# A change to a kernel

A Trainium2 kernel in Tile for eight cores. Each change is traced through the code before it is run; then its result is given, and at the end why.

## The inputs

From the reference program:

~~~python
kernel_name = 'mk_seq_preln_d2_jaxref_r4_528761'
~~~

The reference program's inputs, by name, type and shape, before any split over the cores:

~~~text
L0_attn_x: bfloat16 [4, 2048, 256]
L0_attn_qkv_w: bfloat16 [768, 256]
L0_attn_qkv_b: bfloat16 [768]
L0_attn_proj_w: bfloat16 [256, 256]
L0_attn_proj_b: bfloat16 [256]
L0_attn_projection_matrix: bfloat16 [64, 16]
L0_ffn_ln_gamma: bfloat16 [256]
L0_ffn_ln_beta: bfloat16 [256]
L0_ffn_mu: bfloat16 [256, 16, 16]
L0_ffn_scale: bfloat16 [1]
L0_ffn_w1: bfloat16 [16, 256, 64]
L0_ffn_b1: bfloat16 [16, 64]
L0_ffn_w2: bfloat16 [16, 64, 256]
L0_ffn_b2: bfloat16 [16, 256]
L1_attn_Wq: bfloat16 [256, 256]
L1_attn_Wk: bfloat16 [256, 256]
L1_attn_Wv: bfloat16 [256, 256]
L1_attn_Wo: bfloat16 [256, 256]
L1_ffn_router_w: bfloat16 [32, 256]
L1_ffn_expert_weights: bfloat16 [32, 256, 256]
~~~

## The kernel

This version passes the check below.

~~~python
import numpy as np
import concourse.bass as bass
from concourse import mybir
from concourse.libnrt import PhysicalAddress
from concourse.kernels.custom_comms.operand import DstId, remote_transfer
from concourse.kernels.custom_comms.subchip_allgather import plan
BF = mybir.dt.bfloat16
F32 = mybir.dt.float32
U32 = mybir.dt.uint32
AF = mybir.ActivationFunctionType
ALU = mybir.AluOpType
AX = mybir.AxisListType
PSUM = bass.MemoryType.PSUM
DRAM = bass.MemoryType.DRAM
GROUPS = [list(range(8))]
def input_shard_spec():
    return {
        "L0_attn_x": (("core_a", "core_b"), None, None),
        "L1_attn_Wq": ("hbm", None),
        "L1_attn_Wk": ("hbm", None),
        "L1_attn_Wv": ("hbm", None),
    }
def _tables():
    inv = 1.0 / (np.float32(10000.0) ** (np.arange(0, 16, 2, dtype=np.float32) / np.float32(16)))
    ang = np.arange(2048, dtype=np.float32)[None, :] * inv.astype(np.float32)[:, None]
    cos = np.repeat(np.cos(ang), 2, axis=0)
    sin = np.repeat(np.sin(ang), 2, axis=0)
    cs = np.concatenate([cos, sin], 0).astype(np.float32)
    p = np.arange(128)
    misc = np.zeros((128, 128 + 128 + 8 + 34 + 32), np.float32)
    misc[:, 0:128] = np.eye(128)
    misc[:, 128:256] = (p[:, None] // 32 == p[None, :] // 32) & (p[:, None] % 16 == p[None, :] % 16)
    misc[:, 256:264] = p[:, None] // 16 == np.arange(8)[None, :]
    misc[:, 264:298] = p[:, None] // 64 == np.arange(34)[None, :] // 17
    misc[:, 298:330] = np.arange(32)[None, :]
    return cs, misc
def kernel(tc, ins, outs):
    nc = tc.nc
    V, S, P, G = nc.vector, nc.scalar, nc.tensor, nc.gpsimd
    out = outs[0]
    cs_np, misc_np = _tables()
    cs_d = nc.inline_tensor(cs_np, name="cs_tab")
    misc_d = nc.inline_tensor(misc_np, name="misc_tab")
    rank_h = nc.sync.partition_id() % 2
    def pair_send(cc, sem, src, dst):
        for arm in tc.SwitchCoreId([mybir.EngineType.Pool], n=128):
            me = plan(2, arm.node_id_4 & 1)[arm.pa.phys]
            tr = []
            for dr, w in enumerate(me.writes):
                pa = PhysicalAddress.from_phys(w.dst)
                tr.append(remote_transfer(
                    dst_ids=[DstId(rid=pa.rid, pnc=pa.pnc)], dma_engine_mask=w.engines,
                    remote_sem=sem.sem, src=src(me.rank, dr), dst=dst(me.rank)))
            cc.remote_dma_fused(tr)
    from contextlib import ExitStack
    with ExitStack() as top:
        cst = top.enter_context(tc.tile_pool(name="cst", bufs=1))
        big = top.enter_context(tc.tile_pool(name="big", bufs=1))
        drm = top.enter_context(tc.tile_pool(name="drm", bufs=2, space=DRAM))
        st12 = ExitStack()
        b1 = st12.enter_context(tc.tile_pool(name="b1", bufs=1))
        wk = st12.enter_context(tc.tile_pool(name="wk", bufs=3))
        kvp_ = big.tile([128, 2, 272], F32, name="kvpeer")
        dsp = big.tile([128, 2, 2, 257], F32, name="dsp")
        yall = big.tile([128, 2, 4, 2, 256], BF, name="yall")
        x1 = big.tile([128, 8, 256], F32, name="x1")
        V1 = big.tile([128, 16, 8, 32], BF, name="V1")
        misc = cst.tile([128, 330], F32, name="misc")
        nc.scalar.dma_start(out=misc[:], in_=misc_d[:, :])
        wA = b1.tile([128, 6, 256], BF, name="wA")
        nc.scalar.dma_start(out=wA[:], in_=ins["L0_attn_qkv_w"][:, :].rearrange("(c p) d -> p c d", p=128))
        pm8 = b1.tile([64, 8, 16], BF, name="pm8")
        nc.scalar.dma_start(out=pm8[:], in_=ins["L0_attn_projection_matrix"][:, :].unsqueeze(1).to_broadcast([64, 8, 16]))
        bqc = b1.tile([128, 6], BF, name="bqc")
        nc.scalar.dma_start(out=bqc[:], in_=ins["L0_attn_qkv_b"][:].rearrange("(c p) -> p c", p=128))
        xb = b1.tile([128, 4, 2, 256], BF, name="xb")
        xs = ins["L0_attn_x"][0, :, :]
        xv = xs.rearrange("(i h s p) d -> h i p s d", i=4, h=2, s=2, p=128)
        xv2 = xs.rearrange("(i s h p) d -> h i p s d", i=4, h=2, s=2, p=128)
        for i in range(4):
            v_ = xv2 if i == 3 else xv
            nc.sync.dma_start(out=xb[:, i], in_=v_[bass.ds(rank_h, 1), i].rearrange("o p s d -> (o p) s d"))
        wP = b1.tile([128, 2, 256], BF, name="wP")
        nc.sync.dma_start(out=wP[:], in_=ins["L0_attn_proj_w"][:, :].rearrange("(c p) d -> p c d", p=128))
        muw = b1.tile([128, 2, 256], BF, name="muw")
        nc.sync.dma_start(out=muw[:], in_=ins["L0_ffn_mu"][:, :, :].rearrange("(c p) e s -> p c (e s)", p=128))
        bpr = b1.tile([128, 256], BF, name="bpr")
        V.memset(bpr[:], 0.0)
        nc.sync.dma_start(out=bpr[0:1, :], in_=ins["L0_attn_proj_b"][:].rearrange("(o d) -> o d", o=1))
        gam = b1.tile([128, 2, 256], BF, name="gam")
        bet = b1.tile([128, 2, 256], BF, name="bet")
        for nm, dst in (("gamma", gam), ("beta", bet)):
            for s_ in range(2):
                nc.sync.dma_start(out=dst[:, s_, :], in_=ins["L0_ffn_ln_" + nm][:].partition_broadcast(128))
        scl = b1.tile([128, 1], BF, name="scl")
        nc.sync.dma_start(out=scl[:], in_=ins["L0_ffn_scale"][:].partition_broadcast(128))
        wqkv1 = b1.tile([128, 3, 256], BF, name="wqkv1")
        for c, nm in enumerate(("Wq", "Wk", "Wv")):
            nc.sync.dma_start(out=wqkv1[:, c], in_=ins["L1_attn_" + nm][:, :])
        wO = b1.tile([128, 2, 256], BF, name="wO")
        nc.sync.dma_start(out=wO[:], in_=ins["L1_attn_Wo"][:, :].rearrange("(c p) d -> p c d", p=128))
        rwn = b1.tile([32, 256], BF, name="rwn")
        nc.sync.dma_start(out=rwn[:], in_=ins["L1_ffn_router_w"][:, :])
        b1n = b1.tile([16, 64], BF, name="b1n")
        nc.sync.dma_start(out=b1n[:], in_=ins["L0_ffn_b1"][:, :])
        b2n = b1.tile([16, 256], BF, name="b2n")
        nc.sync.dma_start(out=b2n[:], in_=ins["L0_ffn_b2"][:, :])
        w1 = b1.tile([128, 2, 16, 64], BF, name="w1")
        for c in range(2):
            nc.sync.dma_start(out=w1[:, c], in_=ins["L0_ffn_w1"][:, 128 * c : 128 * c + 128, :].rearrange("e p h -> p e h"))
        w2 = b1.tile([64, 16, 256], BF, name="w2")
        nc.sync.dma_start(out=w2[:], in_=ins["L0_ffn_w2"][:, :, :].rearrange("e p d -> p e d"))
        cs = cst.tile([128, 2048], F32, name="cs")
        for j in range(4):
            nc.sync.dma_start(out=cs[32 * j : 32 * j + 32, :], in_=cs_d[:, :])
        idb = cst.tile([128, 128], BF, name="idb")
        V.tensor_copy(idb[:], misc[:, 0:128])
        dup = cst.tile([128, 128], BF, name="dup")
        G.tensor_copy(dup[:], misc[:, 128:256])
        ones = cst.tile([128, 128], BF, name="ones")
        V.memset(ones[:], 1.0)
        hm = misc[:, 256:264]
        pmask = misc[:, 264:298]
        iota = misc[:, 298:330]
        mhalf = cst.tile([128, 8], F32, name="mhalf")
        V.memset(mhalf[:], -0.5)
        G.memset(V1[:], 1.0)
        BD = b1.tile([128, 8, 64], BF, name="BD")
        WT = b1.tile([128, 2, 6, 128], BF, name="WT")
        WpT = b1.tile([128, 2, 256], BF, name="WpT")
        mun = b1.tile([128, 2, 256], BF, name="mun")
        b1T = b1.tile([64, 16], F32, name="b1T")
        b2T = b1.tile([128, 2, 16], F32, name="b2T")
        WqT = cst.tile([128, 2, 2, 128], BF, name="WqT")
        WkT = cst.tile([128, 2, 2, 128], BF, name="WkT")
        Wv1T = cst.tile([128, 2, 128], BF, name="Wv1T")
        WoT = cst.tile([128, 2, 256], BF, name="WoT")
        rwT = cst.tile([128, 2, 32], BF, name="rwT")
        def rstd(o, v, eps, scale=None):
            n = v.shape[-1]
            t = wk.tile([128, 8], F32, tag="rst", name="rst")
            if scale is None:
                V.tensor_scalar(t[:, 0:n], v, eps, None, ALU.add)
            else:
                V.tensor_scalar(t[:, 0:n], v, scale, eps, ALU.mult, ALU.add)
            G.tensor_tensor(o, t[:, 0:n], mhalf[:, 0:n], ALU.pow)
        def stats(src, mv):
            st = wk.tile([128, 6], F32, tag="st", name="bnst")
            V.bn_stats(st[:], src)
            V.bn_aggr(mv, st[:])
        def ln1(i):
            mv = wk.tile([128, 2, 2], F32, tag="mv", name="mv1")
            for s in range(2):
                stats(xb[:, i, s], mv[:, s])
            rs = wk.tile([128, 2], F32, tag="rs", name="rs1")
            rstd(rs[:], mv[:, :, 1], 1e-5)
            y = wk.tile([128, 2, 256], BF, tag="y", name="y1")
            for s in range(2):
                V.tensor_scalar(y[:, s], xb[:, i, s], mv[:, s, 0:1], rs[:, s : s + 1], ALU.subtract, ALU.mult)
            V.memset(y[:, :, 0:1], 1.0)
            return y
        ys = {0: ln1(0)}
        wS = b1.tile([128, 6, 256], BF, name="wS")
        for c in range(6):
            w0 = wk.tile([128, 1], F32, tag="w0", name="w0")
            V.tensor_copy(w0[:], wA[:, c, 0:1])
            V.tensor_scalar(wS[:, c], wA[:, c], w0[:], None, ALU.subtract)
            V.tensor_copy(wS[:, c, 0:1], bqc[:, c : c + 1])
        with tc.tile_pool(name="ps0", bufs=2, space=PSUM) as ps0:
            pmT = ps0.tile([128, 64], BF, tag="t", name="pmT", bufs=4)
            P.transpose(pmT[:], pm8[:].rearrange("p h j -> p (h j)"), idb[0:64, 0:64])
            pmS = b1.tile([128, 64], F32, name="pmS")
            S.mul(pmS[:], pmT[:], 0.25)
            V.tensor_tensor(BD[:], pmS[:].unsqueeze(1).to_broadcast([128, 8, 64]), hm.unsqueeze(2).to_broadcast([128, 8, 64]), ALU.mult)
            bd = BD[:].rearrange("p h m -> p (h m)")
            for c3 in (1, 2, 0):
                for kc in range(2):
                    t = ps0.tile([128, 2, 128], BF, tag="t", name="trp", bufs=4)
                    for c in range(2):
                        P.transpose(t[:, c], wS[:, 2 * c3 + c, 128 * kc : 128 * kc + 128], idb[:])
                    (S.copy if kc else V.tensor_copy)(WT[:, kc, 2 * c3 : 2 * c3 + 2], t[:])
        xT = b1.tile([128, 2, 1024], BF, name="xT")
        eqT = b1.tile([128, 8, 1024], BF, name="eqT")
        mq = b1.tile([128, 8, 16], F32, name="mq")
        mke = b1.tile([128, 8, 16], F32, name="mke")
        gq = b1.tile([128, 8, 16], F32, name="gq")
        kT = b1.tile([128, 2, 1024], BF, name="kT")
        qT = b1.tile([128, 2, 1024], BF, name="qT")
        kvm = b1.tile([128, 272], F32, name="kvm")
        KV = b1.tile([128, 8, 34], BF, name="KV")
        S1 = b1.tile([128, 16, 17], F32, name="S1")
        yT = b1.tile([128, 4, 2, 256], BF, name="yT")
        dsm = b1.tile([128, 2, 257], F32, name="dsm")
        ccm = tc.collective(replica_groups=GROUPS, shared_outs=[kvp_[:], dsp[:], yall[:]], sems=6, alternate_barrier_sems=True)
        cc = st12.enter_context(ccm)
        with tc.tile_pool(name="ps1", bufs=1, space=PSUM) as ps1:
            def ct(shape, dt, name):
                return ps1.tile(shape, dt, tag="c", name=name, bufs=6)
            kv = ps1.tile([128, 272], F32, tag="kv", name="kv")
            sv = ps1.tile([128, 2], F32, tag="sv", name="sv")
            for i in range(4):
                if i < 3:
                    ys[i + 1] = ln1(i + 1)
                y = ys[i]
                tp = ct([128, 2, 2, 128], BF, "tp1")
                for s in range(2):
                    for kc in range(2):
                        P.transpose(tp[:, kc, s], y[:, s, 128 * kc : 128 * kc + 128], idb[:])
                        P.matmul(sv[:, kc : kc + 1], y[:, s, 128 * kc : 128 * kc + 128], ones[:, 0:1], start=(i == 0 and s == 0 and kc == 0), stop=(i == 3 and s == 1), skip_group_check=True)
                ch = slice(256 * i, 256 * i + 256)
                S.copy(xT[:, :, ch], tp[:].rearrange("p k s q -> p k (s q)"))
                for qk, dst in ((1, kT), (0, qT)):
                    pr = ct([128, 2, 256], F32, "pr")
                    for c in range(2):
                        for kc in range(2):
                            P.matmul(pr[:, c], WT[:, kc, 2 * qk + c], xT[:, kc, ch], start=kc == 0, stop=kc == 1)
                    S.copy(dst[:, :, ch], pr[:])
                for s in range(2):
                    t = 2 * i + s
                    tk = slice(128 * t, 128 * t + 128)
                    vps = ct([128, 256], F32, "vps")
                    for kc in range(2):
                        P.matmul(vps[:], xT[:, kc, tk], WT[:, kc, 4:6].rearrange("p c o -> p (c o)"), start=kc == 0, stop=kc == 1)
                    ek = wk.tile([128, 1024], BF, tag="ek", name="ek")
                    for c in range(2):
                        cp = ct([128, 512], F32, "cp")
                        P.matmul(cp[:], kT[:, c, tk], bd, start=True, stop=True)
                        S.activation(ek[:, 512 * c : 512 * c + 512], cp[:], AF.Exp)
                    e3 = ek[:].rearrange("p (h m) -> p h m", m=64)
                    mh = wk.tile([128, 16, 32], BF, tag="mh", name="mh")
                    V.tensor_tensor(mh[:], e3[:, :, 0:32], e3[:, :, 32:64], ALU.max)
                    V.tensor_tensor(mh[:, :, 0:16], mh[:, :, 0:16], mh[:, :, 16:32], ALU.max)
                    V.tensor_reduce(mke[:, t], mh[:, :, 0:16], AX.X, ALU.max)
                    rk = wk.tile([128, 16], F32, tag="rk", name="rk")
                    V.reciprocal(rk[:], mke[:, t])
                    vh = vps[:].rearrange("p (h v) -> p h v", v=16)
                    vp = wk.tile([128, 16, 17], BF, tag="vp", name="vp")
                    G.tensor_scalar(vp[:, :, 16], rk[:], 0.125, 0.0, ALU.mult, ALU.add)
                    V.scalar_tensor_tensor(vp[:, :, 0:16], vh, 0.125, rk[:].unsqueeze(2).to_broadcast([128, 16, 16]), ALU.mult, ALU.mult)
                    for p in range(8):
                        P.matmul(kv[:, 34 * p : 34 * p + 34], ek[:, 128 * p : 128 * p + 128], vp[:, 2 * p : 2 * p + 2].rearrange("p h v -> p (h v)"), start=(t == 0 and p == 0), stop=t == 7, skip_group_check=True)
            ysb = wk.tile([128, 2, 128], BF, name="ysb", bufs=1)
            V.tensor_copy(ysb[:], sv[:].unsqueeze(2).to_broadcast([128, 2, 128]))
            svp = ct([128, 256], F32, "svp")
            for kc in range(2):
                P.matmul(svp[:], ysb[:, kc], WT[:, kc, 4:6].rearrange("p c o -> p (c o)"), start=kc == 0, stop=kc == 1)
            svs = wk.tile([128, 16, 17], F32, name="svs", bufs=1)
            V.memset(svs[:, :, 16], 1024e-6)
            S.mul(svs[:, :, 0:16], svp[:].rearrange("p (h v) -> p h v", v=16), 1e-6)
            V.tensor_tensor(kvm[:], svs[:].rearrange("p h v -> p (h v)"), kv[:], ALU.add)
            pair_send(cc, cc.sems[0], lambda r, dr: kvm[:], lambda r: kvp_[:, r])
            cc.wait_inc(cc.sems[0], 16, acquire=[kvp_[:]])
            def transp(dst, src, n_in):
                n_out = dst.shape[0]
                t = ct([128, len(src), 128], BF, "trp")
                for c, s_ in enumerate(src):
                    P.transpose(t[0:n_out, c, 0:n_in], s_, idb[0:n_in, 0:n_in])
                S.copy(dst, t[0:n_out, :, 0:n_in])
            def weights():
                musq = b1.tile([128, 2, 256], BF, name="musq")
                G.tensor_tensor(musq[:], muw[:], muw[:], ALU.mult)
                for kc in range(2):
                    transp(WpT[:, kc].rearrange("p (c o) -> p c o", c=2), [wP[:, c, 128 * kc : 128 * kc + 128] for c in range(2)], 128)
                yield
                mn = ct([128, 2], F32, "mn")
                for hf in range(2):
                    for kc in range(2):
                        P.matmul(mn[:, hf : hf + 1], musq[:, kc, 128 * hf : 128 * hf + 128], ones[:, 0:1], start=kc == 0, stop=kc == 1)
                mr = b1.tile([128, 2], F32, name="mr")
                V.tensor_scalar(mr[:], mn[:], 1e-24, None, ALU.max)
                mrr = b1.tile([128, 2], F32, name="mrr")
                G.tensor_tensor(mrr[:], mr[:], mhalf[:, 0:2], ALU.pow)
                dgh = b1.tile([128, 2, 2, 128], BF, name="dgh")
                for hf in range(2):
                    G.tensor_tensor(dgh[:, hf, 0], idb[:], mrr[:, hf : hf + 1].to_broadcast([128, 128]), ALU.mult)
                yield
                for hf in range(2):
                    V.scalar_tensor_tensor(dgh[:, hf, 1], idb[:], mrr[:, hf : hf + 1], dgh[:, hf, 0], ALU.mult, ALU.subtract)
                yield
                rb = ct([128, 2, 128], F32, "rb")
                for hf in range(2):
                    for l in range(2):
                        P.matmul(rb[:, hf], ones[:], dgh[:, hf, l], start=l == 0, stop=l == 1)
                for kc in range(2):
                    V.tensor_tensor(mun[:, kc], muw[:, kc], rb[:].rearrange("p a b -> p (a b)"), ALU.mult)
                yield
                transp(Wv1T[:], [wqkv1[:, 2, 128 * kc : 128 * kc + 128] for kc in range(2)], 128)
                for kc in range(2):
                    transp(WoT[:, kc].rearrange("p (c o) -> p c o", c=2), [wO[:, c, 128 * kc : 128 * kc + 128] for c in range(2)], 128)
                yield
                transp(b1T[:].unsqueeze(1), [b1n[:]], 16)
                transp(b2T[:], [b2n[:, 128 * kc : 128 * kc + 128] for kc in range(2)], 16)
                transp(rwT[:], [rwn[:, 128 * kc : 128 * kc + 128] for kc in range(2)], 32)
                yield
                for wi, dst in ((0, WqT), (1, WkT)):
                    t = ct([128, 2, 128], BF, "trq")
                    for kc in range(2):
                        P.transpose(t[:, kc], wqkv1[:, wi, 128 * kc : 128 * kc + 128], idb[:])
                    s3 = t[:].rearrange("p k (h i two) -> p (k h) i two", h=8, two=2)
                    dv = dst[:].rearrange("p k g (j r) -> p (k g j) r", r=32)
                    S.copy(dv[:, :, 0:16], t[:].rearrange("p k (h r) -> p (k h) r", h=8))
                    dr = dv[:, :, 16:32].rearrange("p h (i two) -> p h i two", two=2)
                    S.mul(dr[:, :, :, 0], s3[:, :, :, 1], -1.0)
                    S.copy(dr[:, :, :, 1], s3[:, :, :, 0])
                    yield
            wgen = weights()
            def finish_kv():
                kvs = b1.tile([128, 272], F32, name="kvs")
                V.tensor_tensor(kvs[:], kvp_[:, 0], kvp_[:, 1], ALU.add)
                V.tensor_tensor(KV[:], kvs[:].rearrange("p (a b) -> p a b", b=34), pmask.unsqueeze(1).to_broadcast([128, 8, 34]), ALU.mult)
                sp = ct([128, 272], F32, "sps")
                P.matmul(sp[:], ones[:], KV[:].rearrange("p a b -> p (a b)"), start=True, stop=True)
                V.tensor_copy(S1[:].rearrange("p a b -> p (a b)"), sp[:])
                V.tensor_scalar(S1[:, :, 16:17], S1[:, :, 16:17], 1.0, None, ALU.add)
            for t in range(8):
                next(wgen, None)
                if t == 4:
                    finish_kv()
                tk = slice(128 * t, 128 * t + 128)
                for c in range(2):
                    cp = ct([128, 512], F32, "cp")
                    P.matmul(cp[:], qT[:, c, tk], bd, start=True, stop=True)
                    V.tensor_reduce(mq[:, t, 8 * c : 8 * c + 8], cp[:].rearrange("p (h m) -> p h m", m=64), AX.X, ALU.max)
                for p2 in range(2):
                    p, th = (t % 4) * 2 + p2, t // 4
                    cp = ct([128, 512], F32, "cpq")
                    P.matmul(cp[:], BD[:, 2 * (p % 4) : 2 * (p % 4) + 2].rearrange("p h m -> p (h m)"), qT[:, p // 4, 512 * th : 512 * th + 512], start=True, stop=True)
                    S.activation(eqT[:, p, 512 * th : 512 * th + 512], cp[:], AF.Exp)
                if t % 4 == 3:
                    S.activation(gq[:, t - 3 : t + 1], mq[:, t - 3 : t + 1], AF.Exp)
                    G.tensor_scalar(gq[:, t - 3 : t + 1], gq[:, t - 3 : t + 1], 8e-6, 0.0, ALU.mult, ALU.add)
            xn = b1.tile([128, 8, 257], BF, name="xn")
            G.memset(xn[:, :, 256:257], 1.0)
            ET = b1.tile([128, 2, 8, 128], BF, name="ET")
            rsum = cst.tile([128, 8], F32, name="rsum")
            sclf = cst.tile([128, 1], F32, name="sclf")
            V.tensor_copy(sclf[:], scl[:])
        with tc.tile_pool(name="ps2", bufs=1, space=PSUM) as ps2:
            dps = [ps2.tile([128, 257], F32, name=f"dps{hf}") for hf in range(2)]
            def tokens_a(i):
                tmp = wk.tile([128, 2, 16, 17], F32, tag="tmp", name="tmp", bufs=2)
                for s in range(2):
                    G.tensor_tensor(tmp[:, s], S1[:], gq[:, 2 * i + s].unsqueeze(2).to_broadcast([128, 16, 17]), ALU.mult)
                nm = wk.tile([128, 2, 16, 17], F32, tag="nm", name="nm", bufs=2)
                for s in range(2):
                    t = 2 * i + s
                    op = ps2.tile([128, 272], F32, tag="o", name="op", bufs=2)
                    for p in range(8):
                        P.matmul(op[:, 34 * p : 34 * p + 34], eqT[:, p, 128 * t : 128 * t + 128], KV[:, p], start=True, stop=True)
                    V.tensor_tensor(nm[:, s], op[:].rearrange("p (h v) -> p h v", v=17), tmp[:, s], ALU.add)
                rd = wk.tile([128, 2, 16], F32, tag="rd", name="rd")
                V.reciprocal(rd[:], nm[:, :, :, 16])
                at = wk.tile([128, 2, 16, 16], BF, tag="at", name="at")
                for s in range(2):
                    V.tensor_tensor(at[:, s], nm[:, s, :, 0:16], rd[:, s].unsqueeze(2).to_broadcast([128, 16, 16]), ALU.mult)
                tp = ps2.tile([128, 2, 2, 128], BF, tag="tp", name="tp2", bufs=2)
                for s in range(2):
                    for kc in range(2):
                        P.transpose(tp[:, s, kc], at[:, s].rearrange("p h v -> p (h v)")[:, 128 * kc : 128 * kc + 128], idb[:])
                aT = wk.tile([128, 2, 2, 128], BF, tag="aT", name="aT", bufs=2)
                S.copy(aT[:], tp[:])
                pp = ps2.tile([128, 2, 256], F32, tag="pp", name="pp", bufs=2)
                for s in range(2):
                    for kc in range(2):
                        P.matmul(pp[:, s], aT[:, s, kc], WpT[:, kc], start=kc == 0, stop=False)
                    P.matmul(pp[:, s], ones[:], bpr[:], start=False, stop=True)
                V.tensor_tensor(x1[:, 2 * i : 2 * i + 2], pp[:], xb[:, i], ALU.add)
                mv = wk.tile([128, 2, 2], F32, tag="mv", name="mv2")
                for s in range(2):
                    stats(x1[:, 2 * i + s], mv[:, s])
                rs = wk.tile([128, 2], F32, tag="rs", name="rs2")
                rstd(rs[:], mv[:, :, 1], 1e-10, 1.0 + 1e-5)
                xg = wk.tile([128, 2, 256], BF, tag="xg", name="xg", bufs=2)
                for s in range(2):
                    V.tensor_scalar(xg[:, s], x1[:, 2 * i + s], mv[:, s, 0:1], rs[:, s : s + 1], ALU.subtract, ALU.mult)
                V.tensor_tensor(xg[:], xg[:], gam[:], ALU.mult)
                V.tensor_tensor(xn[:, 2 * i : 2 * i + 2, 0:256], xg[:], bet[:], ALU.add)
            def tokens_b(i):
                n2 = wk.tile([128, 2], F32, tag="n2", name="n2")
                for s in range(2):
                    sq = wk.tile([128, 256], BF, tag="sq", name="sq", bufs=2)
                    S.activation(sq[:], xn[:, 2 * i + s, 0:256], AF.Square, accum_out=n2[:, s : s + 1])
                V.tensor_scalar(n2[:], n2[:], 1e-24, None, ALU.max)
                rn = wk.tile([128, 2], F32, tag="rn", name="rn")
                G.tensor_tensor(rn[:], n2[:], mhalf[:, 0:2], ALU.pow)
                G.tensor_tensor(rn[:], rn[:], sclf[:].to_broadcast([128, 2]), ALU.mult)
                tp = ps2.tile([128, 2, 2, 128], BF, tag="tp", name="tp3", bufs=2)
                for s in range(2):
                    for kc in range(2):
                        P.transpose(tp[:, s, kc], xn[:, 2 * i + s, 128 * kc : 128 * kc + 128], idb[:])
                xnT = wk.tile([128, 2, 2, 128], BF, tag="xnT", name="xnT", bufs=2)
                S.copy(xnT[:], tp[:])
                lp = ps2.tile([128, 2, 256], F32, tag="pp", name="lp", bufs=2)
                for s in range(2):
                    for kc in range(2):
                        P.matmul(lp[:, s], xnT[:, s, kc], mun[:, kc], start=kc == 0, stop=kc == 1)
                E_ = wk.tile([128, 2, 256], BF, tag="E", name="E_", bufs=2)
                for s in range(2):
                    S.activation(E_[:, s], lp[:, s], AF.Exp, scale=rn[:, s : s + 1], accum_out=rsum[:, 2 * i + s : 2 * i + s + 1])
                return E_
            def tokens_c(i, E_):
                for s in range(2):
                    t = 2 * i + s
                    for hf in range(2):
                        P.matmul(dps[hf][:], E_[:, s, 128 * hf : 128 * hf + 128], xn[:, t], start=t == 0, stop=t == 7)
            def tokens_d(i, E_):
                tp = ps2.tile([128, 2, 2, 128], BF, tag="tp", name="tp4", bufs=2)
                for hf in range(2):
                    for s in range(2):
                        P.transpose(tp[:, hf, s], E_[:, s, 128 * hf : 128 * hf + 128], idb[:])
                S.copy(ET[:, :, 2 * i : 2 * i + 2], tp[:])
            Es = {}
            for op_ in "a0 a1 b0 a2 c0 d0 b1 a3 c1 d1 b2 c2 d2 b3 c3".split():
                i = int(op_[1])
                if op_[0] == "a":
                    tokens_a(i)
                elif op_[0] == "b":
                    Es[i] = tokens_b(i)
                elif op_[0] == "c":
                    tokens_c(i, Es[i])
                else:
                    tokens_d(i, Es[i])
            for hf in range(2):
                (S.copy if hf else V.tensor_copy)(dsm[:, hf], dps[hf][:])
            pair_send(cc, cc.sems[1], lambda r, dr: dsm[:], lambda r: dsp[:, r])
            cc.wait_inc(cc.sems[1], 16, acquire=[dsp[:]])
            tokens_d(3, Es[3])
            V.reciprocal(rsum[:], rsum[:])
            gd = wk.tile([128, 1], F32, name="gd", bufs=1)
            S.activation(gd[:], rsum[:, 7:8], AF.Gelu)
            dsum = wk.tile([128, 2, 257], F32, name="dsum", bufs=1)
            V.tensor_tensor(dsum[:], dsp[:, 0], dsp[:, 1], ALU.add)
            dr_ = wk.tile([128, 2], F32, name="dr_", bufs=1)
            V.reciprocal(dr_[:], dsum[:, :, 256])
            si = wk.tile([128, 2, 256], BF, name="si", bufs=1)
            for hf in range(2):
                V.tensor_scalar(si[:, hf], dsum[:, hf, 0:256], dr_[:, hf : hf + 1], None, ALU.mult)
            siT = wk.tile([128, 2, 256], BF, name="siT", bufs=1)
            for kc in range(2):
                tp = ps2.tile([128, 2, 128], BF, tag="tp", name="tp5", bufs=2)
                for hf in range(2):
                    P.transpose(tp[:, hf], si[:, hf, 128 * kc : 128 * kc + 128], idb[:])
                (S.copy if kc else V.tensor_copy)(siT[:, kc], tp[:].rearrange("p a b -> p (a b)"))
            hp = ps2.tile([64, 256], F32, tag="pp", name="hp", bufs=2)
            for e in range(16):
                for kc in range(2):
                    P.matmul(hp[:, 16 * e : 16 * e + 16], w1[:, kc, e], siT[:, kc, 16 * e : 16 * e + 16], start=kc == 0, stop=kc == 1)
            h1 = wk.tile([64, 16, 16], F32, name="h1", bufs=1)
            V.tensor_tensor(h1[:], hp[:].rearrange("p (e s) -> p e s", s=16), b1T[:].unsqueeze(2).to_broadcast([64, 16, 16]), ALU.add)
            hg = wk.tile([64, 256], BF, name="hg", bufs=1)
            S.activation(hg[:], h1[:].rearrange("p e s -> p (e s)"), AF.Gelu)
            so_p = ps2.tile([128, 2, 256], F32, tag="o", name="so_p", bufs=2)
            for e in range(16):
                for kc in range(2):
                    P.matmul(so_p[:, kc, 16 * e : 16 * e + 16], w2[:, e, 128 * kc : 128 * kc + 128], hg[:, 16 * e : 16 * e + 16], start=True, stop=True)
            soT = wk.tile([128, 2, 256], BF, name="soT", bufs=1)
            for kc in range(2):
                V.tensor_tensor(soT[:, kc].rearrange("p (e s) -> p e s", s=16), so_p[:, kc].rearrange("p (e s) -> p e s", s=16), b2T[:, kc].unsqueeze(2).to_broadcast([128, 16, 16]), ALU.add)
            so = wk.tile([128, 2, 256], BF, name="so", bufs=1)
            for hf in range(2):
                tp = ps2.tile([128, 2, 128], BF, tag="tp", name="tp6", bufs=2)
                for kc in range(2):
                    P.transpose(tp[:, kc], soT[:, kc, 128 * hf : 128 * hf + 128], idb[:])
                S.copy(so[:, hf], tp[:].rearrange("p a b -> p (a b)"))
            gd2 = wk.tile([128, 1], F32, name="gd2", bufs=1)
            S.activation(gd2[:], so[:, 0, 0:1], AF.Exp)
            mv = wk.tile([128, 8, 2], F32, name="mv3", bufs=1)
            rs = wk.tile([128, 8], F32, name="rs3", bufs=1)
            for i in range(4):
                for t in (2 * i, 2 * i + 1):
                    cb_ = ps2.tile([128, 256], F32, tag=("pp", "o")[t % 2], name="cmb", bufs=2)
                    for hf in range(2):
                        P.matmul(cb_[:], ET[:, hf, t], so[:, hf], start=hf == 0, stop=hf == 1)
                    V.scalar_tensor_tensor(x1[:, t], cb_[:], rsum[:, t : t + 1], x1[:, t], ALU.mult, ALU.add)
                    stats(x1[:, t], mv[:, t])
                t2 = slice(2 * i, 2 * i + 2)
                rstd(rs[:, t2], mv[:, t2, 1], 1e-5)
            for i in range(4):
                t2 = slice(2 * i, 2 * i + 2)
                tp = ps2.tile([128, 2, 2, 128], BF, tag="tp", name="tp7", bufs=2)
                y = wk.tile([128, 2, 256], BF, tag="y3", name="y3", bufs=2)
                for s in range(2):
                    t = 2 * i + s
                    V.tensor_scalar(y[:, s], x1[:, t], mv[:, t, 0:1], rs[:, t : t + 1], ALU.subtract, ALU.mult)
                    for kc in range(2):
                        P.transpose(tp[:, kc, s], y[:, s, 128 * kc : 128 * kc + 128], idb[:])
                S.copy(yT[:, i], tp[:].rearrange("p k s q -> p k (s q)"))
                pair_send(cc, cc.sems[2 + i], lambda r, dr, i=i: yT[:, i], lambda r, i=i: yall[:, r, i])
                cc.wait_inc(cc.sems[2 + i], 16, acquire=[yall[:, :, i]])
        st12.close()
        st3 = top
        wk = st3.enter_context(tc.tile_pool(name="wk3", bufs=2))
        b3 = st3.enter_context(tc.tile_pool(name="b3", bufs=1))
        psS = st3.enter_context(tc.tile_pool(name="psS", bufs=2, space=PSUM))
        psO = st3.enter_context(tc.tile_pool(name="psO", bufs=1, space=PSUM))
        psA = st3.enter_context(tc.tile_pool(name="psA", bufs=1, space=PSUM))
        psM = st3.enter_context(tc.tile_pool(name="psM", bufs=2, space=PSUM))
        pP = st3.enter_context(tc.tile_pool(name="pP", bufs=6))
        UN = [(0, 0, 512), (1, 0, 512), (2, 0, 512), (3, 0, 256), (3, 256, 256)]
        Q2 = b3.tile([128, 2, 2048], BF, name="Q2")
        K2 = b3.tile([128, 2, 2048], BF, name="K2")
        ew = b3.tile([128, 2, 32, 256], BF, name="ew")
        for c in range(2):
            for q in range(2):
                nc.sync.dma_start(out=ew[:, c, 16 * q : 16 * q + 16], in_=ins["L1_ffn_expert_weights"][16 * q : 16 * q + 16, 128 * c : 128 * c + 128, :].rearrange("e p d -> p e d"))
        oall = [b3.tile([128, 2, u[2] // 256, 128], BF, name=f"oall{k}") for k, u in enumerate(UN)]
        land = [b3.tile([128, 8, u[2] // 256, 256], BF, name=f"land{k}") for k, u in enumerate(UN)]
        cc = st3.enter_context(tc.collective(replica_groups=GROUPS, shared_outs=[o[:] for o in oall] + [l[:] for l in land], sems=10, alternate_barrier_sems=True))
        def yrhs(qi, kc):
            if qi == 3:
                return yall[:, :, qi, kc, :].rearrange("p h (s q) -> p s h q", s=2)
            return yall[:, :, qi, kc, :]
        def proj_items(qi):
            sl = slice(512 * qi, 512 * qi + 512)
            for g in range(2):
                kp = psM.tile([128, 512], F32, tag="m", name="kp")
                for kc in range(2):
                    P.matmul(kp[:], WkT[:, kc, g], yrhs(qi, kc), start=kc == 0, stop=kc == 1)
                km = wk.tile([128, 512], BF, tag="km", name="km")
                V.tensor_tensor(km[:], kp[:], cs[:, sl], ALU.mult)
                yield 500
                qp = psM.tile([128, 512], F32, tag="m", name="qp")
                for kc in range(2):
                    P.matmul(qp[:], WqT[:, kc, g], yrhs(qi, kc), start=kc == 0, stop=kc == 1)
                V.tensor_tensor(Q2[:, g, sl], qp[:], cs[:, sl], ALU.mult)
                k2 = psM.tile([128, 512], F32, tag="m", name="k2")
                P.matmul(k2[:], dup[:], km[:], start=True, stop=True)
                V.tensor_copy(K2[:, g, sl], k2[:])
                yield 750
            vp4 = psM.tile([128, 4, 128], F32, tag="m", name="vp4")
            for kb in range(4):
                h_, s_ = (kb % 2, kb // 2) if qi == 3 else (kb // 2, kb % 2)
                for kc in range(2):
                    P.matmul(vp4[:, kb], yall[:, h_, qi, kc, 128 * s_ : 128 * s_ + 128], Wv1T[:, kc], start=kc == 0, stop=kc == 1)
            V.tensor_copy(V1[:, 4 * qi : 4 * qi + 4, :, 0:16], vp4[:].rearrange("p k (h v) -> p k h v", v=16))
            yield 550
        st = {}
        def moe_prep(k):
            ci, q0, nq = UN[k]
            ns = nq // 256
            s0 = q0 // 256
            ts = [2 * ci + s0 + s for s in range(ns)]
            y4T = wk.tile([128, 2, 128 * ns], BF, tag=f"y4T{ns}", name="y4T")
            wT = wk.tile([32, 128 * ns], BF, tag=f"wT{ns}", name="wT")
            tp = psM.tile([128, ns, 2, 128], BF, tag="m", name="tp8")
            for s in range(ns):
                for kc in range(2):
                    P.transpose(tp[:, s, kc], oall[k][:, kc, s, :], idb[:])
            oT = wk.tile([128, ns, 2, 128], BF, tag="oT", name="oT")
            V.tensor_copy(oT[:], tp[:])
            yield -900
            ap_ = psM.tile([128, ns, 256], F32, tag="m", name="ap_")
            for s in range(ns):
                for kc in range(2):
                    P.matmul(ap_[:, s], oT[:, s, kc], WoT[:, kc], start=kc == 0, stop=kc == 1)
            mv = wk.tile([128, ns, 2], F32, tag="mv", name="mv4")
            V.tensor_tensor(x1[:, ts[0] : ts[0] + ns], ap_[:], x1[:, ts[0] : ts[0] + ns], ALU.add)
            for s in range(ns):
                stats(x1[:, ts[s]], mv[:, s])
            rs = wk.tile([128, ns], F32, tag="rs", name="rs4")
            rstd(rs[:], mv[:, :, 1], 1e-5)
            y = wk.tile([128, ns, 256], BF, tag="y", name="y4")
            for s in range(ns):
                V.tensor_scalar(y[:, s], x1[:, ts[s]], mv[:, s, 0:1], rs[:, s : s + 1], ALU.subtract, ALU.mult)
            yield -3600
            tp = psM.tile([128, ns, 2, 128], BF, tag="m", name="tp9")
            for s in range(ns):
                for kc in range(2):
                    P.transpose(tp[:, s, kc], y[:, s, 128 * kc : 128 * kc + 128], idb[:])
            V.tensor_copy(y4T[:].rearrange("p k (s q) -> p s k q", s=ns), tp[:])
            yield -900
            lg = psM.tile([128, ns, 32], F32, tag="m", name="lg")
            for s in range(ns):
                for kc in range(2):
                    P.matmul(lg[:, s], y4T[:, kc, 128 * s : 128 * s + 128], rwT[:, kc], start=kc == 0, stop=kc == 1)
            ls = wk.tile([128, ns, 32], F32, tag="ls", name="ls")
            V.tensor_copy(ls[:], lg[:])
            wt = wk.tile([128, ns, 32], BF, tag="wt", name="wt")
            for s in range(ns):
                m8 = wk.tile([128, 8], F32, tag="m8", name="m8")
                i8 = wk.tile([128, 8], U32, tag="i8", name="i8")
                V.max_with_indices(m8[:], i8[:], ls[:, s])
                i8f = wk.tile([128, 2], F32, tag="i8f", name="i8f")
                V.tensor_copy(i8f[:], i8[:, 0:2])
                nm1 = wk.tile([128, 1], F32, tag="nm1", name="nm1")
                V.tensor_scalar(nm1[:], m8[:, 0:1], -1.0, None, ALU.mult)
                ex = wk.tile([128, 32], F32, tag="ex", name="ex")
                sm = wk.tile([128, 1], F32, tag="sm", name="sm")
                S.activation(ex[:], ls[:, s], AF.Exp, bias=nm1[:], accum_out=sm[:])
                rsm = wk.tile([128, 1], F32, tag="rsm", name="rsm")
                V.reciprocal(rsm[:], sm[:])
                mk = wk.tile([128, 32], F32, tag="mkk", name="mkk")
                V.tensor_scalar(mk[:], iota, i8f[:, 0:1], None, ALU.is_equal)
                V.scalar_tensor_tensor(mk[:], iota, i8f[:, 1:2], mk[:], ALU.is_equal, ALU.add)
                V.scalar_tensor_tensor(wt[:, s], ex[:], rsm[:], mk[:], ALU.mult, ALU.mult)
            yield -4800
            tw = psM.tile([32, ns, 128], BF, tag="m", name="tw")
            for s in range(ns):
                P.transpose(tw[:, s], wt[:, s], idb[:])
            V.tensor_copy(wT[:], tw[:].rearrange("p s q -> p (s q)"))
            wd = drm.tile([32, 128 * ns], BF, tag=f"wd{ns}", name="wd")
            nc.sync.dma_start(out=wd[:], in_=wT[:])
            wB = pP.tile([128, 32, 128 * ns], BF, tag="wB", name="wB", bufs=2)
            for q0_, q1_ in ((0, 4), (4, 10), (10, 16), (16, 24), (24, 32)):
                nc.sync.dma_start(out=wB[:, q0_:q1_], in_=wd[q0_:q1_, :].rearrange("e t -> (e t)").partition_broadcast(128).rearrange("p (e t) -> p e t", e=q1_ - q0_))
            st[k] = (y4T, wB, ts)
            yield -6500
        def moe_main(k):
            ci, q0, nq = UN[k]
            ns = nq // 256
            y4T, wB, ts = st[k]
            ac = psA.tile([128, ns, 256], F32, tag="ac", name="ac")
            for e in range(32):
                z = pP.tile([128, 2, 128 * ns], BF, tag="z", name="z", bufs=6)
                V.tensor_tensor(z[:], y4T[:], wB[:, e].unsqueeze(1).to_broadcast([128, 2, 128 * ns]), ALU.mult)
                for s in range(ns):
                    for kc in range(2):
                        P.matmul(ac[:, s], z[:, kc, 128 * s : 128 * s + 128], ew[:, kc, e], start=(e == 0 and kc == 0 and s == 0), stop=(e == 31 and kc == 1), skip_group_check=True)
                    yield 265
            ob = wk.tile([128, ns, 256], BF, tag="obf", name="obf")
            V.tensor_tensor(ob[:], ac[:], x1[:, ts[0] : ts[0] + ns], ALU.add)
            inc = cc.remote_dma_broadcast_einops(land[k][:].rearrange("p r s d -> p r (s d)"), ob[:].rearrange("p s d -> p (s d)"), remote_sem=cc.sems[5 + k], repeat="R p f -> S p R f")
            cc.wait_inc(cc.sems[5 + k], inc, acquire=[land[k][:]])
            for b in range(4):
                base = 512 * ci + q0
                if ns == 2:
                    ov = out[b, base : base + 512, :].rearrange("(c p) d -> p c d", p=128)
                else:
                    ov = out[b, base : base + 256, :].rearrange("(c p) d -> p c d", p=128)
                (nc.sync if b % 2 else nc.scalar).dma_start(out=ov, in_=land[k][:, 2 * b : 2 * b + 2].rearrange("p h s d -> p (h s) d"))
            yield 0
        class Filler:
            def __init__(self):
                self.now = 0
                self.credit = 0
                self.pcred = 0
                self.ptot = 3 * 3050
                self.proj = []
                self.prep = []
                self.main = []
                self.done = -1
            def need(self, chunk):
                while self.proj and self.proj[0][0] <= chunk:
                    for _ in self.proj.pop(0)[1]:
                        pass
            def step_prep(self, force=False):
                if not self.prep:
                    return 0
                e = self.prep[0]
                if (UN[e[0]][2] == 512 and e[0] > self.done + 2) or (self.now < e[2] and not force):
                    return 0
                c = next(e[1], None)
                if c is None:
                    self.prep.pop(0)
                    self.main.append([e[0], moe_main(e[0]), e[2]])
                    return 1
                e[2] = max(self.now, e[2]) - c
                return 250
            def step_main(self, force=False):
                if not self.main:
                    return 0
                e = self.main[0]
                if self.now < e[2] and not force:
                    return 0
                c = next(e[1], None)
                if c is None:
                    self.done = e[0]
                    self.main.pop(0)
                    if self.main:
                        self.main[0][2] = max(self.main[0][2], self.now + 1500)
                    return 1
                return c
            def step_proj(self):
                if not self.proj:
                    return 0
                c = next(self.proj[0][1], None)
                if c is None:
                    self.proj.pop(0)
                    return 1
                return c
            def one(self):
                return self.step_prep() or self.step_main()
            def step(self, n, left):
                if self.proj:
                    self.pcred += self.ptot / 17
                    while self.proj and self.pcred > 0:
                        self.pcred -= self.step_proj()
                self.credit = min(self.credit + left, 1500)
                while self.credit > 0:
                    c = self.one()
                    if not c:
                        break
                    self.credit -= c
            def drain(self):
                while self.prep or self.main:
                    c = self.step_prep() or self.step_main()
                    if not c:
                        c = self.step_prep(True) or self.step_main(True)
                        self.now = max(self.now, self.main[0][2] if self.main else 0)
                    self.now += c
        fil = Filler()
        steps = []
        for k, (ci, q0, nq) in enumerate(UN):
            nkb = (512 * ci + q0 + nq) // 128
            npk = 512 // nq
            for g in range(2):
                for kb0 in range(0, nkb, npk):
                    steps.append((k, g, kb0, npk, nkb))
        Pt = {}
        Oc = {}
        ons = {}
        def qk(n, hp_):
            k, g, kb0, npk, nkb = steps[n]
            ci, q0, nq = UN[k]
            Q0 = 512 * ci + q0
            sp = psS.tile([128, 2, npk, nq], F32, tag="S", name="sp")
            pt = pP.tile([128, 2, npk, nq], BF, tag="P", name="pt")
            for b in range(npk):
                kb = kb0 + b
                c0 = max(0, 128 * kb - Q0)
                for jj in range(2):
                    j = 2 * hp_ + jj
                    P.matmul(sp[:, jj, b, c0:nq], K2[32 * j : 32 * j + 32, g, 128 * kb : 128 * kb + 128], Q2[32 * j : 32 * j + 32, g, Q0 + c0 : Q0 + nq], start=True, stop=True, tile_position=(32 * j, 0))
            c00 = max(0, 128 * kb0 - Q0)
            c01 = max(0, 128 * (kb0 + npk - 1) - Q0)
            if npk == 1 or c01 == c00:
                S.activation(pt[:, :, :, c00:nq], sp[:, :, :, c00:nq], AF.Exp, scale=0.25)
            else:
                for b in range(npk):
                    c0 = max(0, 128 * (kb0 + b) - Q0)
                    S.activation(pt[:, :, b, c0:nq], sp[:, :, b, c0:nq], AF.Exp, scale=0.25)
            for b in range(npk):
                c0 = 128 * (kb0 + b) - Q0
                if c0 >= 0:
                    G.affine_select(pt[:, :, b, c0 : c0 + 128], pt[:, :, b, c0 : c0 + 128], pattern=[[0, 2], [1, 128]], compare_op=ALU.is_ge, fill=0.0, base=0, channel_multiplier=-1)
            Pt[n, hp_] = pt
        def av(n):
            k, g, kb0, npk, nkb = steps[n]
            ci, q0, nq = UN[k]
            Q0 = 512 * ci + q0
            if kb0 == 0:
                Oc[k, g] = psO.tile([128, nq], F32, tag="O", name="O")
            O = Oc[k, g]
            for b in range(npk):
                kb = kb0 + b
                c0 = max(0, 128 * kb - Q0)
                for j in range(4):
                    P.matmul(O[32 * j : 32 * j + 32, c0:nq], V1[:, kb, 4 * g + j, :], Pt[n, j // 2][:, j % 2, b, c0:nq], start=kb == 0, stop=kb == nkb - 1, tile_position=(0, 32 * j))
            if kb0 + npk == nkb:
                ob = wk.tile([128, nq], BF, tag="ob", name="ob")
                V.tensor_copy(ob[:], O[:])
                return (k, g, ob)
        def fin(k, g, ob):
            nq = UN[k][2]
            nt = nq // 128
            if g == 0:
                ons[k] = wk.tile([128, nt, 2, 64], BF, tag="on", name="on")
            on = ons[k]
            tp = psM.tile([128, nt, 4, 32], BF, tag="m", name="tpo")
            for c in range(nt):
                P.transpose(tp[:, c].rearrange("p a b -> p (a b)"), ob[:, 128 * c : 128 * c + 128], idb[:])
            rc = wk.tile([128, nt, 4], F32, tag="rc", name="rc")
            V.reciprocal(rc[:], tp[:, :, :, 16])
            V.tensor_tensor(on[:, :, g].rearrange("p c (j v) -> p c j v", v=16), tp[:, :, :, 0:16], rc[:].unsqueeze(3).to_broadcast([128, nt, 4, 16]), ALU.mult)
            if g == 1:
                hn = nt // 2
                pair_send(cc, cc.sems[k], lambda r, dr: on[:, hn * dr : hn * dr + hn], lambda r: oall[k][:, r])
                cc.wait_inc(cc.sems[k], 16, acquire=[oall[k][:]])
                fil.prep.append([k, moe_prep(k), fil.now + 5500])
        need = {0: 0, 1: 1, 2: 2, 3: 3}
        with tc.manual_schedule(engines={mybir.EngineType.PE}):
            for _ in proj_items(0):
                pass
            fil.proj = [(qi, proj_items(qi)) for qi in range(1, 4)]
            qk(0, 0)
            late = None
            for n in range(len(steps) + 2):
                if n < len(steps):
                    qk(n, 1)
                if n + 1 < len(steps):
                    fil.need(need[UN[steps[n + 1][0]][0]])
                    qk(n + 1, 0)
                if late:
                    fin(*late)
                    late = None
                if 1 <= n <= len(steps):
                    late = av(n - 1)
                if n < len(steps):
                    k, g, kb0, npk, nkb = steps[n]
                    ci, q0, nq = UN[k]
                    cols = sum(nq - max(0, 128 * (kb0 + b) - 512 * ci - q0) for b in range(npk))
                    t = 120 + 4 * cols / 1.2
                    fil.now += t
                    fil.step(n, t - 3 * cols / 1.95 - 200)
            fil.drain()
~~~

## The check

Each version is built for the chip and then run in the instruction-level simulator with its race detector on. The run must end, and the outputs must be finite and agree with the reference within bounds. A version can fail by a data race, a semaphore race, a deadlock, NaN or inf, wrong values, a read of memory that it has not written, or a refusal by the build. The simulator fills memory that was never written with NaN and refuses most reads of bytes that still belong to an earlier tile. Tile gives a tile its slot at its first write; tiles of one tag take their slots in the order in which the code first writes them, while other ready work may be reordered; a deadlock over slots is found when the kernel is built. The race detector takes semaphore waits and drains, with what follows from them, as order. Queue order serves between TensorE's matmuls and transposes, except in the row-tile case below; on another engine it does not order a compute instruction's write after an earlier compute instruction's read, whatever the distance. It also counts as data races, when nothing orders them, two engines on one PSUM bank and 32-partition quadrant, reads included; two matmuls from different row tiles of one tiling mode into one bank and quadrant; and two Pool instructions in which different Q7 cores both read or both write the same 16 partitions, the cores being counted from each operand's start partition. A wait on an engine's compute instruction covers its earlier compute instructions. Most reads of SBUF or PSUM bytes last written under another tensor's name are refused, padding included.

## Change 1, to the kernel above

~~~diff
--- before.py
+++ after.py
@@ -548,7 +548,7 @@
                     P.transpose(tp[:, s, kc], oall[k][:, kc, s, :], idb[:])
             oT = wk.tile([128, ns, 2, 128], BF, tag="oT", name="oT")
             V.tensor_copy(oT[:], tp[:])
-            yield -900
+            yield -700
             ap_ = psM.tile([128, ns, 256], F32, tag="m", name="ap_")
             for s in range(ns):
                 for kc in range(2):
@@ -568,7 +568,7 @@
                 for kc in range(2):
                     P.transpose(tp[:, s, kc], y[:, s, 128 * kc : 128 * kc + 128], idb[:])
             V.tensor_copy(y4T[:].rearrange("p k (s q) -> p s k q", s=ns), tp[:])
-            yield -900
+            yield -700
             lg = psM.tile([128, ns, 32], F32, tag="m", name="lg")
             for s in range(ns):
                 for kc in range(2):
@@ -593,7 +593,7 @@
                 V.tensor_scalar(mk[:], iota, i8f[:, 0:1], None, ALU.is_equal)
                 V.scalar_tensor_tensor(mk[:], iota, i8f[:, 1:2], mk[:], ALU.is_equal, ALU.add)
                 V.scalar_tensor_tensor(wt[:, s], ex[:], rsm[:], mk[:], ALU.mult, ALU.mult)
-            yield -4800
+            yield -4300
             tw = psM.tile([32, ns, 128], BF, tag="m", name="tw")
             for s in range(ns):
                 P.transpose(tw[:, s], wt[:, s], idb[:])
@@ -604,7 +604,7 @@
             for q0_, q1_ in ((0, 4), (4, 10), (10, 16), (16, 24), (24, 32)):
                 nc.sync.dma_start(out=wB[:, q0_:q1_], in_=wd[q0_:q1_, :].rearrange("e t -> (e t)").partition_broadcast(128).rearrange("p (e t) -> p e t", e=q1_ - q0_))
             st[k] = (y4T, wB, ts)
-            yield -6500
+            yield -6000
         def moe_main(k):
             ci, q0, nq = UN[k]
             ns = nq // 256
@@ -680,17 +680,25 @@
                 return c
             def one(self):
                 return self.step_prep() or self.step_main()
-            def step(self, n, left):
+            def step(self, left):
+                used = 0
                 if self.proj:
                     self.pcred += self.ptot / 17
                     while self.proj and self.pcred > 0:
-                        self.pcred -= self.step_proj()
+                        c = self.step_proj()
+                        self.pcred -= c
+                        used += c
                 self.credit = min(self.credit + left, 1500)
                 while self.credit > 0:
                     c = self.one()
                     if not c:
                         break
                     self.credit -= c
+                    used += c
+                if used < 500:
+                    w = psA.tile([128, 2, 256], F32, tag="ac", name="warm")
+                    for _ in range(int((630 - used) / 130)):
+                        P.matmul(w[:, 0], WoT[:, 0, 0:128], WoT[:, 1], start=True, stop=True)
             def drain(self):
                 while self.prep or self.main:
                     c = self.step_prep() or self.step_main()
@@ -766,7 +774,7 @@
                 hn = nt // 2
                 pair_send(cc, cc.sems[k], lambda r, dr: on[:, hn * dr : hn * dr + hn], lambda r: oall[k][:, r])
                 cc.wait_inc(cc.sems[k], 16, acquire=[oall[k][:]])
-                fil.prep.append([k, moe_prep(k), fil.now + 5500])
+                fil.prep.append([k, moe_prep(k), fil.now + 4000])
         need = {0: 0, 1: 1, 2: 2, 3: 3}
         with tc.manual_schedule(engines={mybir.EngineType.PE}):
             for _ in proj_items(0):
@@ -791,5 +799,5 @@
                     cols = sum(nq - max(0, 128 * (kb0 + b) - 512 * ci - q0) for b in range(npk))
                     t = 120 + 4 * cols / 1.2
                     fil.now += t
-                    fil.step(n, t - 3 * cols / 1.95 - 200)
+                    fil.step(t - 3 * cols / 1.95 - 200)
             fil.drain()
~~~

### Trace

1. The diff, hunk by hunk.
   - `moe_prep` yields: -900 becomes -700 (twice), -4800 becomes -4300, -6500 becomes -6000. These are pacing numbers read into `e[2]`; no buffer is touched.
   - `step(self, left)`: drops `n` and counts `used` over `step_proj` and `one`.
   - New block: when `used < 500`, a tile `w` [128, 2, 256] F32 from `psA`, tag `"ac"`, name `warm`, gets one to four matmuls from `WoT`.
   - `fin`: the prep delay goes from 5500 to 4000.
   - Call site: `fil.step(t - 3 * cols / 1.95 - 200)`.

2. Signature. The sole `step` call is `fil.step(t - ...)`, which matches `def step(self, left)`. The old body did not use `n`. This closes.

3. Operands of the new matmul. The stationary operand `WoT[:, 0, 0:128]` is [128, 128] BF, the moving operand `WoT[:, 1]` is [128, 256] BF, and the output `w[:, 0]` is [128, 256] F32, 1 KiB per partition. The tile is 2 KiB, one bank, the same as `ac` at ns = 2. `WoT` is written in `weights()` by `transp(WoT[:, kc]...)`, which runs to its end over the eight `next(wgen, None)` calls. The product K=128, M=128, N=256 is legal. Every matmul has start and stop set and nothing reads `w`, so no stale value can reach an output.

4. PSUM space. `psS` takes two tiles of 4 KiB, four banks; `psO` one, `psA` one, `psM` two: eight in all. The warm tile shares tag `"ac"` in a pool with `bufs=1`, so no bank is added. That also means exactly one slot for `ac` and `warm` together.

5. Question: can `warm` be first written while an `ac` tile is unfinished? `moe_main` is a generator: `ac = psA.tile(...)` is followed by 32 experts times `ns` groups of matmuls, with `yield 265` after each group. For ns = 2 that is 64 yields; only then comes `V.tensor_tensor(ob[:], ac[:], ...)`. `ac` therefore lives across many calls of `step`, so the schedule must be run by hand.

6. Step times. With cols = 512, t = 120 + 1706.7 = 1826.7 and left = 839. With 384, t = 1400 and left = 609. With 256, t = 973.3 and left = 379.5. With 128, t = 546.7 and left = 150. Unit 0 is n = 0..7, unit 1 is n = 8..23, unit 2 is n = 24..47.

7. First trips. Unit 0 takes 2 × 4746.7 = 9493. At n = 8 `now` = 11320. `fin` of unit 0, g = 1, runs at n = 9, giving a ready time of 15320. Projection adds 538 of credit per step against 9150 in total, and `need` only removes work, so `proj` is empty by about n = 18.

8. Prep of unit 0. It fires at n = 11 (16800, next at 17500), n = 12 (18627, next at 22227), n = 16 (23373, next at 24073), n = 17 (25200, next at 29500) and n = 20 (30680, next at 36680). Steps such as n = 21, 22, 23 and 24 do nothing once `proj` is empty: `used` = 0, so four warm matmuls are emitted. No `ac` exists yet; each `warm` tile finishes and frees the slot for the next. Those trips are harmless.

9. Main of unit 0 starts. At n = 25 `now` = 37253 ≥ 36680; the prep generator ends and `main` is appended. Credit is 1500: 1 for the end, then six trips of 265, used 1591. `ac` holds the sole slot. `fin` of unit 1 also ran at n = 25 with `now` = 35427, so its prep is ready at 39427.

10. Middle trips, main groups per step:
    - n = 26: credit 748, three groups.
    - n = 27: prep 250, three groups.
    - n = 28: prep 250, two groups; next prep at 46333.
    - n = 29: three groups.
    - n = 30 (46387): prep 250, two groups.
    - n = 31 (48213): prep 250, two groups; next prep at 52513.
    - n = 32 (kb0 = 8, cols 512): credit 807, four groups.
    - n = 33 (cols 384): credit 356, two groups, used 530, no warm.

    The running total is 27 groups, and credit is about -174.

11. n = 34 (kb0 = 10, cols 256): `now` = 52413, below 52513, so prep waits. Credit is -174 + 379.5 = 205; one group, used = 265. The test `used < 500` holds and `int((630 - 265) / 130)` = 2 warm matmuls are emitted. Main stands at 28 of 64 groups, so `ac` is live. Small rounding does not matter: a prep trip there costs 250, also below 500.

12. Can the order rescue this? The slot of `ac` is released after all its accessors: groups 29 to 64 and the final VectorE add. Those matmuls are traced after the warm ones, inside `with tc.manual_schedule(engines={mybir.EngineType.PE})`, which fixes the TensorE order as written. The first warm matmul waits for the release of `ac`; the release waits for `ac` matmuls queued behind it on the same engine. Nothing breaks this cycle. One slot under `bufs=1` excludes a second bank.

13. Could the bank simply be shared, giving wrong sums instead? The Trainium skill's PSUM page says a matmul with `first_mm` clears the written bits of its whole bank on the quadrants it writes, which would wreck `ac`. Tile gives distinct live tiles distinct slots, though, so the wait comes before any such overwrite.

14. Remaining places. At n = 35 (cols 128) credit is about 90, and used is at most one group or prep trip, so the same pattern recurs. The shorter yields and the 4000 delay move only issue places; `cc.wait_inc(..., acquire=[oall[k][:]])` still orders the reads of `oall`. `drain` emits no warm matmuls.

15. Weighing. The slot cycle at n = 34 follows from fixed build-time arithmetic and does not depend on timing at run time. It precedes any numeric effect. The forecast is that the build finds a deadlock over the sole `ac` slot.

Verdict before the run: it deadlocks (chance of passing: 3 in 100).

### Result

The version deadlocked.

~~~text
concourse.bass_interp.DeadlockException: Deadlock detected!
Tile warm_3507 (needed by I-3508, InstMatmult from kernel.py::701) is waiting for a slot of tag 'ac' of pool 'psA' (bufs=1); all of that tag's slots are held by ac_3212.
Tile z_3644 (needed by I-3645, InstTensorTensor from kernel.py::615) is waiting for a slot of tag 'z' (without tag= or offset=, a tile's tag is its name) of pool 'pP' (bufs=6); all of that tag's slots are held by z_3556, z_3562, z_3592, z_3612, z_3618, z_3638.
If the tiles on a line above must be live at the same time, raise bufs= for their tag or give some of them another tag.
Core 0, ins I-3509, InstMatmult from kernel.py::701 deadlocked waiting for instruction I-3508, InstMatmult from kernel.py::701 to start in instruction I-3509
Core 0, ins I-3512, InstMatmult from kernel.py::731 deadlocked waiting for instruction I-3509, InstMatmult from kernel.py::701 to start in instruction I-3512
Core 0, ins I-3513, InstMatmult from kernel.py::731 deadlocked waiting for instruction I-3512, InstMatmult from kernel.py::731 to start in instruction I-3513
Core 0, ins I-3514, InstActivation from kernel.py::735 deadlocked waiting for instruction I-3512, InstMatmult from kernel.py::731 to complete in instruction I-3514
Core 0, ins I-3514, InstActivation from kernel.py::735 deadlocked waiting for instruction I-3513, InstMatmult from kernel.py::731 to complete in instruction I-3514
Core 0, ins I-3515, InstTensorScalarAffineSelect from kernel.py::743 deadlocked waiting for instruction I-3514, InstActivation from kernel.py::735 to complete in instruction I-3515
Core 0, ins I-3518, InstMatmult from kernel.py::731 deadlocked waiting for instruction I-3512, InstMatmult from kernel.py::731 to start in instruction I-3518
Core 0, ins I-3519, InstMatmult from kernel.py::731 deadlocked waiting for instruction I-3518
~~~

## Trying a fix

Steps 11 and 12 found this: `warm_3507` needs the only `ac` slot, held by `ac_3212`. The wait of `z_3644` follows from it. A repair can supply a slot that never stays live across a `yield`; `psM` tag `"m"` does, and keeps the warm matmuls during `moe_main`.

~~~diff
--- before.py
+++ after.py
@@ -697,5 +697,5 @@
                     used += c
                 if used < 500:
-                    w = psA.tile([128, 2, 256], F32, tag="ac", name="warm")
+                    w = psM.tile([128, 2, 256], F32, tag="m", name="warm")
                     for _ in range(int((630 - used) / 130)):
                         P.matmul(w[:, 0], WoT[:, 0, 0:128], WoT[:, 1], start=True, stop=True)
~~~

Every `psM` tile is copied out by VectorE before its generator yields, so a warm tile waits only for work that needs no later TensorE instruction. It is 2 KiB, the size of `kp`, so PSUM stays at eight banks. `ac` is again alone in `psA`. The remaining risk is a fault in the new pacing, over `wB` or `y4T` slots; their holders are consumed in order, which makes that unlikely. Chance of passing: 88 in 100.

The patched version passed the check.

The run confirms that moving `warm` to `psM` tag `"m"` removes the cycle; the patched version was not run on a chip. One sentence before the run was too broad: not every `psM` tile is copied out before a generator yields. `kp`, `qp` and `ap_` are read by VectorE arithmetic, `tpo` belongs to `fin`, which is no generator, and `warm` has no reader. In each case the last use is traced before the next `yield` or the end of the function, so the argument stands. The patch cures the fault for the check and keeps the warm matmuls while `ac` is live. In return `warm` takes turns in two slots with tiles such as `kp` and `tp8`, and may wait for VectorE to read one. The shorter delays passed along with it, but no run tested them alone.

## Why change 1 failed

The deciding rule is one slot under `bufs=1` against a fixed TensorE order. It comes from the code: `psA` has `bufs=1`, and `tc.manual_schedule(engines={mybir.EngineType.PE})` keeps the order as written. Before the change only `moe_main` wrote tag `"ac"`. `step_main` always advances `self.main[0]` and finishes it before the next, so no two `ac` tiles were open together.

On a chip. The build stops while the instructions are being ordered, so no program exists and nothing reaches a chip.

The trace in hindsight. Step 12 decided it, and steps 6 to 11 supplied the place. Recounted, they hold: `now` = 37253 at n = 25, 25 groups after n = 32, 27 after n = 33, 28 after n = 34, `now` = 52413, two warm matmuls. The result settles the question of step 13: the builder makes the tile wait for the slot and does not share the bank. The patched version passed with every pacing number of the change in place, so the choice of slot was the fault and the pacing only set where it first showed.

To carry over. When a change adds a tile to an existing tag, list every generator that keeps a tile of that tag open across calls, and count the open tiles against `bufs`. If the new tile's first write can come while they hold every slot, and their release needs an instruction placed after that write in an order fixed by `tc.manual_schedule`, the build deadlocks. Run the pacing counters to see whether such a place is reached.
